# Second layer's edge list regrouped to one chunk per group, with new PSUM pair rotation and batched tile-index loads

A Trainium2 kernel in raw Bass, reviewed for correctness before it was run.

## The reference

~~~python
import numpy as np
import jax
import jax.numpy as jnp
def _softmax(x, axis=-1):
    return jax.nn.softmax(x, axis=axis)
def _gelu(x):
    return jax.nn.gelu(x, approximate=True)
def _silu(x):
    return jax.nn.silu(x)
def _sigmoid(x):
    return jax.nn.sigmoid(x)
def _layernorm(x, axis=-1, eps=1e-05):
    m = jnp.mean(x, axis=axis, keepdims=True)
    v = jnp.var(x, axis=axis, keepdims=True)
    return (x - m) / jnp.sqrt(v + eps)
def _scatter_add(tgt, idx, src, axis=0):
    return tgt.at[idx].add(src)
def _segment_sum(src, seg, n):
    return jax.ops.segment_sum(src, seg, n)
kernel_name = 'mk_gnn_resnorm_d2_gnn_r8_466ef2'
def setup_inputs(seed: int=0):
    np.random.seed(seed)
    _w = jnp.asarray
    def _rec_inputs():
        import jax
        import jax.numpy as jnp
        _gk = jax.random.key(seed)
        x = -0.0002117 + 1 * jax.random.normal(jax.random.fold_in(_gk, 1), (6250, 512), jnp.float32)
        _s = jax.random.randint(jax.random.fold_in(_gk, 2), (50000,), 0, 6250, jnp.int32)
        _d = jax.random.randint(jax.random.fold_in(_gk, 3), (50000,), 0, 6250, jnp.int32)
        _loop = jnp.arange(6250, dtype=jnp.int32)
        src = jnp.concatenate([_s, _d, _loop])
        dst = jnp.concatenate([_d, _s, _loop])
        _o = jnp.argsort(dst, stable=True)
        src = src[_o]
        dst = dst[_o]
        return (x, src, dst)
    x, src, dst = _rec_inputs()
    def _L0_gnn_setup():
        import jax, jax.numpy as jnp
        import numpy as np
        N_NODES = 6250
        key = jax.random.key(seed)
        ks = jax.random.split(key, 5)
        d_in, d_out = (512, 512)
        n_edges = 100000
        x = jax.random.normal(ks[0], (N_NODES, d_in), dtype=jnp.float32)
        edge_index = jax.random.randint(ks[1], (2, n_edges), 0, N_NODES, dtype=jnp.int64)
        s = 1.0 / np.sqrt(d_in)
        W_l = jax.random.uniform(ks[2], (d_out, d_in), dtype=jnp.float32, minval=-s, maxval=s)
        b_l = jax.random.uniform(ks[3], (d_out,), dtype=jnp.float32, minval=-s, maxval=s)
        W_r = jax.random.uniform(ks[4], (d_out, d_in), dtype=jnp.float32, minval=-s, maxval=s)
        return {'x': x, 'edge_index': edge_index, 'W_l': W_l, 'b_l': b_l, 'W_r': W_r}
    _L0_gnn_all = _L0_gnn_setup()
    _L0_gnn_in = {k: v for k, v in _L0_gnn_all.items() if k in ('W_l', 'b_l', 'W_r')}
    del _L0_gnn_all
    def _L1_gnn_setup():
        import jax, jax.numpy as jnp
        import numpy as np
        N_NODES = 1250
        N_EDGES = 20000
        DIM = 512
        LN_EPS = 1e-05
        key = jax.random.key(seed)
        ks = jax.random.split(key, 6)
        scale = 1.0 / np.sqrt(DIM)
        h = jax.random.normal(ks[0], (N_NODES, DIM), dtype=jnp.float32)
        edge_index = jax.random.randint(ks[1], (2, N_EDGES), 0, N_NODES, dtype=jnp.int32)
        W_self = jax.random.normal(ks[2], (DIM, DIM), dtype=jnp.float32) * scale
        b_self = jnp.zeros((DIM,), dtype=jnp.float32)
        W_neigh = jax.random.normal(ks[3], (DIM, DIM), dtype=jnp.float32) * scale
        b_neigh = jnp.zeros((DIM,), dtype=jnp.float32)
        ln_gamma = jnp.ones((DIM,), dtype=jnp.float32)
        ln_beta = jnp.zeros((DIM,), dtype=jnp.float32)
        return {'h': h, 'edge_index': edge_index, 'W_self': W_self, 'b_self': b_self, 'W_neigh': W_neigh, 'b_neigh': b_neigh, 'ln_gamma': ln_gamma, 'ln_beta': ln_beta}
    _L1_gnn_all = _L1_gnn_setup()
    _L1_gnn_in = {k: v for k, v in _L1_gnn_all.items() if k in ('W_self', 'b_self', 'W_neigh', 'b_neigh', 'ln_gamma', 'ln_beta')}
    del _L1_gnn_all
    return {'x': x, 'src': src, 'dst': dst, 'L0_gnn_W_l': _L0_gnn_in['W_l'], 'L0_gnn_b_l': _L0_gnn_in['b_l'], 'L0_gnn_W_r': _L0_gnn_in['W_r'], 'L1_gnn_W_self': _L1_gnn_in['W_self'], 'L1_gnn_b_self': _L1_gnn_in['b_self'], 'L1_gnn_W_neigh': _L1_gnn_in['W_neigh'], 'L1_gnn_b_neigh': _L1_gnn_in['b_neigh'], 'L1_gnn_ln_gamma': _L1_gnn_in['ln_gamma'], 'L1_gnn_ln_beta': _L1_gnn_in['ln_beta']}
def reference(x, src, dst, L0_gnn_W_l, L0_gnn_b_l, L0_gnn_W_r, L1_gnn_W_self, L1_gnn_b_self, L1_gnn_W_neigh, L1_gnn_b_neigh, L1_gnn_ln_gamma, L1_gnn_ln_beta):
    import jax
    import jax.numpy as jnp
    def _L0_gnn_ref(x, edge_index, W_l, b_l, W_r):
        import jax, jax.numpy as jnp
        import numpy as np
        N_NODES = 6250
        x_l = x @ W_l.T + b_l
        src, dst = (edge_index[0], edge_index[1])
        agg = jax.ops.segment_sum(x_l[src], dst, num_segments=N_NODES)
        deg = jax.ops.segment_sum(jnp.ones_like(src, dtype=x.dtype), dst, num_segments=N_NODES)
        out_l = agg / jnp.maximum(deg, 1.0)[:, None]
        out_r = x @ W_r.T
        return out_l + out_r
    def _L1_gnn_ref(h, edge_index, W_self, b_self, W_neigh, b_neigh, ln_gamma, ln_beta):
        import jax, jax.numpy as jnp
        import numpy as np
        N_NODES = 1250
        N_EDGES = 20000
        DIM = 512
        LN_EPS = 1e-05
        n = h.shape[0]
        src = edge_index[0]
        dst = edge_index[1]
        msg = h[dst] @ W_neigh.T + b_neigh
        neigh = jax.ops.segment_sum(msg, src, num_segments=n)
        deg = jax.ops.segment_sum(jnp.ones(src.shape, h.dtype), src, num_segments=n)
        deg = jnp.maximum(deg, 1.0)
        neigh = neigh / deg[:, None]
        out = jax.nn.relu(h @ W_self.T + b_self + neigh)
        x = h + out
        mean = jnp.mean(x, axis=-1, keepdims=True)
        var = jnp.mean(jnp.square(x - mean), axis=-1, keepdims=True)
        return (x - mean) * jax.lax.rsqrt(var + LN_EPS) * ln_gamma + ln_beta
    edge_index = jnp.stack([src, dst])
    x = _layernorm(x + _L0_gnn_ref(x, edge_index, L0_gnn_W_l, L0_gnn_b_l, L0_gnn_W_r), axis=-1)
    x = _layernorm(x + _L1_gnn_ref(x, edge_index, L1_gnn_W_self, L1_gnn_b_self, L1_gnn_W_neigh, L1_gnn_b_neigh, L1_gnn_ln_gamma, L1_gnn_ln_beta), axis=-1)
    return x
_drawn_inputs = setup_inputs
def setup_inputs(seed=0):
    import zlib
    import numpy as np
    out = dict(_drawn_inputs(seed))
    spreads = {'L1_gnn_b_self': (0.0, 0.268),
     'L1_gnn_b_neigh': (0.0, 0.27),
     'L1_gnn_ln_gamma': (1.0, 0.2),
     'L1_gnn_ln_beta': (0.0, 0.1)}
    factors = {}
    for name, (base, spread) in spreads.items():
        noise = np.random.default_rng([zlib.crc32(name.encode()), seed]).standard_normal(out[name].shape)
        drawn = base * np.exp(spread * noise) if base else spread * noise
        out[name] = jnp.asarray(drawn.astype(out[name].dtype))
    for name, factor in factors.items():
        out[name] = (out[name] * factor).astype(out[name].dtype)
    return out
~~~

## The kernel before

This version passed the check below.

Parts that the change does not touch are left out, as marked.

~~~python
import concourse.bass as bass
from concourse import mybir
from contextlib import ExitStack
P = 128
def gnn_two_layers(nc, x, src, dst, w_l_t, b_l, w_r_t, w_self_t, b_self, w_neigh_t, b_neigh, gamma, beta, out):
    f32, f16, bf16, i32 = mybir.dt.float32, mybir.dt.float16, mybir.dt.bfloat16, mybir.dt.int32
    ALU, ACT, AX = mybir.AluOpType, mybir.ActivationFunctionType, mybir.AxisListType
    ds = bass.ds
    N, D = x.shape
    E = src.shape[0]
    T = -(-N // P)
    LAST = N - (T - 1) * P
    KC = D // P
    U = 16
    H = U // 2
    EC = -(-(-(-E // P)) // U) * U
    EFULL, EREST = E // EC, E - E // EC * EC
    GROUP = (2, 2)
    GROUPS = [-(-(-(-E // (P * g)) + T - 1) * g // U) * U // g for g in GROUP]
    assert all((E + T * (P * g - 1)) // (P * g) <= n for n, g in zip(GROUPS, GROUP))
    CHUNKS = [n * g for n, g in zip(GROUPS, GROUP)]
    WIN = P * GROUP[0]
    NWIN = -(-E // WIN)
    WB = 4
    WP = NWIN // WB
    WREST = E - (NWIN - 1) * WIN
    assert WB * WP == NWIN and GROUPS[0] <= 512 and NWIN + T - 1 <= GROUPS[0]
    CW = max(CHUNKS)
    EPS = 1e-5
    GB = 8
    SB = 8
    PB = 4
    TW = 2 * D + 4
    XS = 14
    HS = 10
    assert D ** 0.5 * 2 ** HS < 65504
    BATCH = 7
    NOWHERE = 8191
    assert NOWHERE // P >= T
    assert T % BATCH == 0 and BATCH <= GB
    ctx = ExitStack()
    with ctx:
        def sb(name, shape, dt):
            return ctx.enter_context(nc.sbuf_tensor(name, shape, dt))
        def sem(name):
            return ctx.enter_context(nc.semaphore(name))
        tri = sb("tri", [P, P], f32)
        ones = sb("ones", [P, P], f32)
        ident = sb("ident", [P, P], f32)
        iota_node = sb("iota_node", [P, P], f16)
        iota_chunk = sb("iota_chunk", [P, CW], f16)
        iota_bin = sb("iota_bin", [P, T], f32)
        eps = sb("eps", [P, 1], f32)
        zeros = sb("zeros", [P, D + 1], f32)
        edges = sb("edges", [P, 2, EC], i32)
        flat = sb("flat", [P, 6 * EC], f32)
        inta, intb = (flat[:, k * EC:(k + 1) * EC].bitcast(i32) for k in (0, 1))
        val1, val2, run, pos = (flat[:, k * EC:(k + 1) * EC] for k in (2, 3, 4, 5))
        hi, lo = run, pos
        W4 = "p (b j) -> p b j"
        win_i = [flat[0:WP, k * WB * WIN:(k + 1) * WB * WIN].rearrange(W4, b=WB).bitcast(i32) for k in (0, 1)]
        win_f = [flat[0:WP, k * WB * WIN:(k + 1) * WB * WIN].rearrange(W4, b=WB) for k in (2, 3)]
        win_t = flat[0:WP, 4 * WB * WIN:4 * WB * WIN + WB * P].rearrange(W4, b=WB)
        binf = sb("binf", [P, EC], f16)
        nchi = sb("nchi", [T, 1], i32)
        nch = sb("nch", [T, 1], f32)
        base = sb("base", [T, 1], f32)
        cs_col = sb("cs_col", [T, 1], f32)
        tri_mark = sb("tri_mark", [P, P], bf16)
        unit = sb("unit", [P, 2 * T - 1], bf16)
        past_bins = sb("past_bins", [T, 1], f32)
        w_ti = sb("w_ti", [WP, 2, WB], i32)
        w_tf = sb("w_tf", [WP, 2, WB], f32)
        w_n = sb("w_n", [WP, WB], f32)
        w_0 = sb("w_0", [WP, WB], f32)
        w_1 = sb("w_1", [WP, WB], f32)
        w_d = sb("w_d", [WP, WB], f32)
        bad = sb("bad", [P, 1], f32)
        unsorted = sb("unsorted", [1, 1], i32)
        spot = sb("spot", [P, 2 * PB, P], f16)
        put1 = sb("put1", [P, PB, P], f16)
        put2 = sb("put2", [P, PB, P], f16)
        where = sb("where", [P, PB, CW], f16)
        w_hot = where[0:WP, :, :].bitcast(f32).rearrange("p a c -> p (a c)")[:, 0:WB * GROUPS[0]].rearrange(
            "p (b c) -> p b c", b=WB)
        MB = PB
        RB = (3, 2)
        ACT_CLEARS = 4
        RANKING = CHUNKS[0] // U - EC // U
        RIDE = U // GROUP[0]
        AHEAD = T - RANKING * RIDE
        assert 1 <= AHEAD <= MB
        HC = EC // 2
        MARK = 2.0 ** 18
        assert P * CW < MARK and T <= 64 and HC <= 512 and P * CW // 2 <= 60000
        mask = [where[:, k, 0:EC] for k in range(MB)]
        count_of, ahead = flat[0:T, 4 * EC:5 * EC], flat[0:T, 0:EC]
        start_i, part_i = (flat[0:T, k * EC:(k + 1) * EC].bitcast(i32) for k in (5, 1))
        start_hi, start_lo = (flat[0:T, 0:EC].bitcast(f16)[:, k * EC:(k + 1) * EC] for k in (0, 1))
        g_idx = [sb(f"g_idx{l}", [P, CHUNKS[l]], i32) for l in range(2)]
        g_loc = [sb(f"g_loc{l}", [P, CHUNKS[l]], f32) for l in range(2)]
        g_tile = [sb(f"g_tile{l}", [1, CHUNKS[0]], i32) for l in range(2)]
        dst_next = g_idx[1][:, 0:EC]
        past = g_loc[1][0:T, :]
        idx_ring = sb("idx_ring", [P, 2 * U], i32)
        loc_ring = sb("loc_ring", [P, 2 * U], f32)
        lo_ring = sb("lo_ring", [P, U], f16)
        hi_ring = sb("hi_ring", [P, U], f32)
        rows = sb("rows", [P, GB, TW], f16)
        onehot = sb("onehot", [P, SB, P], bf16)
        HB = 4
        apart = sb("apart", [P, 2 * HB, P], f16)
        row_unit = sb("row_unit", [P, 1], f32)
        PAIR = [0, 1, 2, 0, 1, 2, 0, 1]
        G1 = GROUP[1]
        assert len(PAIR) * G1 == U and CHUNKS[1] % (2 * U) == 0
        def pair_before(q):
            return next(d for d in range(1, len(PAIR) + 1) if PAIR[(q - d) % len(PAIR)] == PAIR[q])
        wide = flat[:, D:7 * D].bitcast(f16)
        rest = edges[:, :, :].bitcast(f16).rearrange("p a c -> p (a c)")
        rows1 = [rows[:, k, :] for k in range(GB)] + [wide[:, k * TW:(k + 1) * TW] for k in range(5)]
        rows1 += [g_loc[0][:].bitcast(f16)[:, 0:TW], g_idx[0][:].bitcast(f16)[:, 0:TW], rest[:, 4 * D:4 * D + TW]]
        assert len(rows1) == U and 5 * TW <= 12 * D and 4 * D + TW <= 4 * EC
        hot1 = [onehot[:, 4 * k:4 * k + 4, :] for k in range(2)] + [a[:, :, :].bitcast(bf16) for a in (put1, put2)]
        acc = sb("acc", [P, T, D + 1], f32)
        rdeg = sb("rdeg", [P, T], f32)
        has = sb("has", [P, T], f32)
        top = sb("top", [P, T], f32)
        scale = sb("scale", [P, T], f32)
        inv = sb("inv", [P, T], f32)
        tail = sb("tail", [P, T, 2], f32)
        w_a = sb("w_a", [P, KC, D], f32)
        w_b = sb("w_b", [P, KC, D], f32)
        pick = [w[0:T, :, :].rearrange("p k n -> p (k n)").bitcast(f16).rearrange("p (b m) -> p b m", m=P) for w in (w_a, w_b)]
        PICK = 2 * KC * D // P
        vec = [where[:, :, :].bitcast(f32).rearrange("p a c -> p (a c)")[:, k * D:(k + 1) * D] for k in range(3)]
        vec += [edges[:, :, :].bitcast(f32).rearrange("p a c -> p (a c)")[:, k * D:(k + 1) * D] for k in range(2)]
        OB = 4
        plain = rows[:, :, :].rearrange("p b w -> p (b w)")
        own = plain[:, 0:2 * OB * D].bitcast(f32).rearrange("p (b d) -> p b d", b=OB)
        res = plain[:, 2 * OB * D:2 * (OB + 2) * D].bitcast(f32).rearrange("p (b d) -> p b d", b=2)
        assert 2 * (OB + 2) * D <= 6 * TW
        res_tab = rows[:, 6:8, :]
        mean_nb = flat[:, 0:2 * D].rearrange("p (b d) -> p b d", b=2)
        t_nb = flat[:, 2 * D:4 * D].rearrange("p (b d) -> p b d", b=2)
        t_own = flat[:, 4 * D:6 * D].rearrange("p (b d) -> p b d", b=2)
        r, y = flat[:, 6 * D:7 * D], flat[:, 7 * D:8 * D]
        hin, uout, h_t = (flat[:, k * D:(k + 1) * D] for k in (8, 7, 0))
        part_t = [flat[:, 0:D], flat[:, D:2 * D], w_b[:, 2, :], w_b[:, 3, :]]
        junk = [a[:, :, :].rearrange("p a c -> p (a c)").bitcast(bf16) for a in (put1, put2)]
# ... lines 151 to 164 left out
        ps = ctx.enter_context(nc.psum_tensor("ps", [P, 8, 512], f32))
        tables = [nc.dram_tensor(f"table{l}", [T * P, TW], f16, kind="Internal").ap() for l in range(2)]
        h_dram = nc.dram_tensor("h_scratch", [T * P, D], f32, kind="Internal").ap()
        u_dram = nc.dram_tensor("u_scratch", [T * P, D], f32, kind="Internal").ap()
        hb_dram = nc.dram_tensor("hb_scratch", [T * P, D], f32, kind="Internal").ap()
# ... lines 170 to 196 left out
        for l in range(2):
            for name in ("mask", "used", "max", "cs", "cscol", "cscp", "past", "starts", "tile", "spot", "where", "put", "placed",
                         "list"):
                lists[l][name] = sem(f"s_{name}{l}")
# ... lines 201 to 249 left out
        XG = 12
        def chunk0(layer):
            return layer * CHUNKS[0]
        def group0(layer):
            return layer * GROUPS[0]
        def slot_tiles(slots, k):
            return (T - 1 - k) // slots + 1
        def stored(layer, t, k):
            n = (t - k) // 2 + 1
            return 32 * n if layer == 0 else 32 * slot_tiles(2, k) + 16 * n
        def loaded(layer, t, k):
            return 16 * (layer * slot_tiles(OB, k) + (t - k) // OB + 1)
        def over_tiles(eng, body):
            for t in range(OB):
# ... lines 264 to 269 left out
        def mod2(t, k):
            return k % 2
        FULL16 = EFULL // 16 * 16
        @block.sync
        def _(sp):
# ... lines 275 to 297 left out
            for layer in range(2):
# ... lines 299 to 307 left out
                def load(t, k, n=P):
                    sp.dma_start(own[0:n, k, :], source[ds(t * P, n), :] if not isinstance(t, int)
                                 else source[t * P:t * P + n, :]).then_inc(s_own[k], 16)
                    if layer == 1:
                        sp.dma_start(u_in[k], u_dram[ds(t * P, P), :] if not isinstance(t, int)
                                     else u_dram[t * P:t * P + P, :]).then_inc(s_uin[k], 16)
                        sp.dma_start(hb[:, k, :], hb_dram[ds(t * P, P), :] if not isinstance(t, int)
                                     else hb_dram[t * P:t * P + P, :]).then_inc(s_hbin[k], 16)
                def tile(t, k):
                    rows_of = (lambda a: a[t * P:t * P + n, :]) if isinstance(t, int) else (lambda a: a[ds(t * P, n), :])
                    if layer == 0:
# ... lines 319 to 322 left out
                    else:
# ... lines 324 to 328 left out
                        sp.dma_start(rows_of(target), res[0:n, k % 2, :]).then_inc(s_st[k % 2], 16)
                        return
                    if not isinstance(t, int) or t + OB < T:
                        last = isinstance(t, int) and t + OB == T - 1
                        load(t + OB, k, LAST if last else P)
                if layer == 1:
# ... lines 335 to 360 left out
                    sp.wait_ge(s_hst, 16 * T)
                sp.wait_ge(s_mm, chunk0(layer) + CHUNKS[layer])
                for t in range(OB):
                    load(t, t)
                if layer == 0:
                    sp.wait_ge(lists[1]["placed"], EC)
                    for n, a in enumerate((b_l, b_self, b_neigh, gamma, beta)):
                        sp.dma_start(vec[n], a.rearrange("(o d) -> o d", o=1).to_broadcast([P, D])).then_inc(s_vec, 16)
                over_tiles(sp, tile)
            for k in range(2):
                sp.wait_ge(s_st[k], stored(1, T - 1 - (T - 1 - k) % 2, k))
        @block.gpsimd
        def _(pool):
            nc.gpsimd.iota(iota_node[:], pattern=[[1, P]], base=0, channel_multiplier=0,
                           allow_small_or_imprecise_dtypes=True).then_inc(s_iota, 1)
            nc.gpsimd.iota(iota_chunk[:], pattern=[[1, CW]], base=0, channel_multiplier=0,
                           allow_small_or_imprecise_dtypes=True).then_inc(s_iota, 1)
            nc.gpsimd.iota(iota_bin[:], pattern=[[1, T]], base=0, channel_multiplier=0,
# ... lines 379 to 395 left out
            def tails(i, first=False):
                for k in range(BATCH):
                    if not first:
                        pool.wait_ge(s_tab[k], 16 * i)
                    nc.gpsimd.tensor_copy(rows[:, k, 2 * D:2 * D + 4].bitcast(i32),
                                          tail[:, ds(BATCH * i + k, 1), :].rearrange("p o c -> p (o c)").bitcast(i32)).then_inc(s_tail, 1)
            tails(0, first=True)
            with pool.Fori(1, T // BATCH) as i:
                tails(i)
            for layer in range(2):
# ... lines 406 to 416 left out
                def gathers(i, first=False):
                    for k in range(U):
                        if k % H == 0:
                            pool.wait_ge(s_idx, (layer * CHUNKS[0]) // H + 2 * i + k // H + 1)
                        if not (first and k < GB):
                            used = chunk0(layer) + U * i + k - GB + 1
# ... lines 423 to 445 left out
                if layer == 0:
                    gathers(0, first=True)
                    with pool.Fori(1, CHUNKS[0] // U) as i:
                        gathers(i)
                else:
                    pool.wait_ge(s_mm, chunk0(1))
                    far_gathers(0, first=True)
                    with pool.Fori(1, CHUNKS[1] // (2 * U)) as i:
                        far_gathers(i)
            pool.wait_ge(s_deg, 2)
# ... lines 456 to 466 left out
        def _(dve):
            V = nc.vector
# ... lines 469 to 506 left out
            for b in range(WB):
                V.tensor_scalar(win_t[:, b, :], ones[0:WP, :], w_d[:, b:b + 1], None, ALU.mult)
                link(V.tensor_scalar(w_hot[:, b, :], iota_chunk[0:WP, 0:GROUPS[0]], w_0[:, b:b + 1], None, ALU.is_ge))
                V.scalar_tensor_tensor(w_hot[:, b, :], iota_chunk[0:WP, 0:GROUPS[0]], w_1[:, b:b + 1],
                                       w_hot[:, b, :], ALU.is_lt, ALU.mult).then_inc(s_whot, 1)
            dve.wait_ge(s_flag, 2)
            V.tensor_scalar(unsorted[:], ps[0:1, 0, 64:65], 1.0, None, ALU.min).then_inc(s_flag, 1)
            group = "p (c g) -> p c g"
            def maxima(k0, k1):
                for k in range(k0, k1):
                    tiles = slice(k * XG, min((k + 1) * XG, T))
                    dve.wait_ge(s_x[k], 16)
                    link(V.tensor_reduce(top[:, tiles], acc[:, tiles, 0:D], AX.X, ALU.max, apply_absolute_value=True))
            maxima(0, 2)
            dve.wait_ge(s_win, 1)
            tile_of = pos[:, 0:GROUPS[0]]
            link(V.tensor_tensor(tile_of, ps[:, 1, 0:GROUPS[0]], iota_chunk[:, 0:GROUPS[0]], ALU.add))
            link(V.tensor_scalar(tile_of, tile_of, float(T - 1), 0.0, ALU.min, ALU.max))
            link(V.tensor_copy(g_tile[0][:, 0:GROUPS[0]], tile_of[0:1, :]))
            for s in range(2):
                link(V.tensor_copy(g_idx[0][:].rearrange(group, g=2)[:, :, s], ps[:, 2 + s, 0:GROUPS[0]]))
                link(V.scalar_tensor_tensor(g_loc[0][:].rearrange(group, g=2)[:, :, s], tile_of, -float(P),
                                            ps[:, 4 + s, 0:GROUPS[0]], ALU.mult, ALU.add))
            def make_mask(s, n, b):
                if n >= MB:
                    dve.wait_ge(s["used"], n - MB + 1)
                V.tensor_scalar(mask[n % MB], binf[:], iota_bin[:, b:b + 1], None, ALU.is_equal).then_inc(s["mask"], 1)
            def bin_starts(layer):
                key, other, s = edges[:, 1 - layer, :], edges[:, layer, :], lists[layer]
                g = GROUP[layer]
                link(V.tensor_scalar(inta, key, 7, None, ALU.arith_shift_right))
                link(V.tensor_copy(binf[:], inta))
                for b in range(MB):
                    make_mask(s, b, b)
                link(V.tensor_scalar(inta, other, 3, None, ALU.arith_shift_right))
                link(V.tensor_copy(val1, inta))
                link(V.tensor_scalar(inta, other, 7, 8, ALU.bitwise_and, ALU.logical_shift_left))
                link(V.tensor_scalar(intb, key, 127, None, ALU.bitwise_and))
                link(V.scalar_tensor_tensor(val2, inta, 1.0, intb, ALU.add, ALU.add))
                for b in range(MB, T):
                    make_mask(s, b, b)
                dve.wait_ge(s["used"], T)
                halves = "p (h c) -> p h c"
                link(V.tensor_copy(count_of.rearrange(halves, h=2), ps[0:T, 6:8, 0:HC]))
                link(V.tensor_tensor_scan(ahead, count_of, count_of, 0.0, ALU.add, ALU.bypass))
                link(V.tensor_scalar(nchi[:], ahead[:, EC - 1:EC], float(P * g - 1), None, ALU.add))
                link(V.tensor_scalar(nchi[:], nchi[:], 7 + g - 1, None, ALU.arith_shift_right))
                V.tensor_copy(nch[:], nchi[:]).then_inc(s["cs"], 1)
                for b in range(MB):
                    make_mask(s, T + b, b)
                dve.wait_ge(s["cscol"], 1)
                V.tensor_copy(cs_col[:], ps[0:T, 6, 0:1]).then_inc(s["cscp"], 1)
                dve.wait_ge(s["cscp"], 1)
                V.tensor_scalar(past, iota_chunk[0:T, :], cs_col[:, 0:1], None, ALU.is_ge).then_inc(s["past"], 1)
                link(V.tensor_scalar(base[:], cs_col[:], float(P * g), None, ALU.mult))
                link(V.scalar_tensor_tensor(start_i, ahead, base[:, 0:1], count_of, ALU.add, ALU.subtract))
                link(V.tensor_scalar(part_i, start_i, 7, 6, ALU.arith_shift_right, ALU.logical_shift_left))
                link(V.tensor_copy(start_hi, part_i))
                link(V.tensor_scalar(part_i, start_i, 127, None, ALU.bitwise_and))
                V.tensor_scalar(start_lo, part_i, 0.5, None, ALU.mult).then_inc(s["starts"], 1)
                dve.wait_ge(s["starts"], 1)
                link(V.memset(pos, MARK - 1.0))
                dve.wait_ge(s["tile"], 1)
                n = GROUPS[layer]
                half = n // 2
                V.tensor_copy(g_tile[layer][:, 0:n].rearrange("p (h c) -> p h c", h=2),
                              ps[0:1, 6:8, 0:half]).then_inc(s["list"], 1)
            def bin_rank(layer, b):
                s = lists[layer]
                halves = "p (h c) -> p h c"
                dve.wait_ge(s["used"], T + b + 1)
                if b:
                    dve.wait_ge(s["max"], b)
                at = 2 * (b % RB[layer])
                V.tensor_tensor(pos.rearrange(halves, h=2), pos.rearrange(halves, h=2), ps[:, at:at + 2, 0:HC],
                                ALU.max).then_inc(s["max"], 1)
                if b + MB < T:
                    make_mask(s, T + b + MB, b + MB)
            def places(layer):
                dve.wait_ge(lists[layer]["max"], T)
                link(V.tensor_scalar(inta, pos, -MARK, None, ALU.add))
                link(V.tensor_scalar(intb, inta, 7, None, ALU.arith_shift_right))
                link(V.tensor_copy(hi, intb))
                link(V.tensor_scalar(intb, inta, 127, None, ALU.bitwise_and))
                link(V.tensor_copy(lo, intb))
            def unpack(layer):
                s, n = lists[layer], CHUNKS[layer]
                dve.wait_ge(s["placed"], EC)
                halves = "p (h c) -> p h c"
                v2i, v2h = (flat[:, k:k + n].bitcast(i32) for k in ((6 * D, 6 * D + n) if layer else (0, 1024)))
                link(V.tensor_copy(v2i.rearrange(halves, h=2), ps[:, 2:4, 0:n // 2]))
                link(V.tensor_scalar(v2h, v2i, 8, None, ALU.arith_shift_right))
# ... lines 599 to 602 left out
            dve.wait_ge(s_flag, 3)
            flag = dve.value_load(unsorted[0:1, 0:1], min_val=0, max_val=1)
            with dve.If(flag > 0):
                outer, steps[0], chain[0] = steps[0], 0, v_gen
# ... lines 607 to 610 left out
                def bin_column(c, k, first=False):
# ... lines 612 to 617 left out
                    V.tensor_scalar(put2[:, k, :], iota_node[:], lo[:, ds(col, 1)], val2[:, ds(col, 1)],
                                    ALU.is_equal, ALU.mult)
                    V.tensor_scalar(where[:, k, 0:CHUNKS[0]], iota_chunk[:, 0:CHUNKS[0]], hi[:, ds(col, 1)], None,
                                    ALU.is_equal).then_inc(s["where"], 1)
                for k in range(PB):
# ... lines 623 to 630 left out
            link(V.tensor_scalar(top[:], top[:], 2.0 ** -60, None, ALU.max))
            link(V.tensor_scalar(top[:].bitcast(i32), top[:].bitcast(i32), 0x7F800000, None, ALU.bitwise_and))
            link(V.tensor_scalar(scale[:], top[:], 2.0 ** -XS, None, ALU.mult))
            V.reciprocal(inv[:], scale[:]).then_inc(s_scale, 1)
# ... lines 635 to 657 left out
            def add(layer, i, q, first=False):
                g = GROUP[layer]
                done = group0(layer) + U // g * i + q
                tile = dve.value_load(g_tile[layer][0:1, ds(U // g * i + q, 1)], min_val=0, max_val=T - 1)
                if not (first and q == 0):
                    dve.wait_ge(s_acc, done)
                dve.wait_ge(s_mm, chunk0(layer) + U * i + g * (q + 1))
                part = ps[:, 4 + 2 * (q % 2):6 + 2 * (q % 2), :].rearrange("p b c -> p (b c)")[:, 0:D + 1]
                tile_acc = acc[:, ds(tile, 1), :].rearrange("p o d -> p (o d)")
                V.tensor_tensor(tile_acc, tile_acc, part, ALU.add).then_inc(s_acc, 1)
            def spots(i, k, first):
# ... lines 669 to 683 left out
                if not (first and k < PB):
                    dve.wait_ge(s["placed"], col - PB + 1)
                V.tensor_scalar(where[:, k % PB, 0:CHUNKS[1]], iota_chunk[:, 0:CHUNKS[1]], hi_ring[:, k:k + 1], None,
                                ALU.is_equal).then_inc(s["where"], 1)
            def evict(t):
                dve.wait_ge(s_lproj, t + 1)
                if not (isinstance(t, int) and t == 0):
                    dve.wait_ge(s_lst, 16 * t)
                V.tensor_tensor(uout, ps[:, 1, :], vec[1], ALU.add).then_inc(s_lev, 1)
            def add_beta(t):
                dve.wait_ge(s_lin, 16 * (t + 1))
                if not (isinstance(t, int) and t == 0):
                    dve.wait_ge(s_hst, 16 * t)
                V.tensor_tensor(hbout, hin, vec[4], ALU.add).then_inc(s_lhb, 1)
            def chunks(layer, i, first=False, last=False, place=None, rank=False):
                g = GROUP[layer]
                for k in range(U):
                    if k % H == 0 and not (first and layer == 0 and k == 0):
                        dve.wait_ge(s_hot, chunk0(layer) + U * i + k)
                    if k == 0:
                        hand_over(layer, i, 1)
                        dve.wait_ge(s_idx, (layer * CHUNKS[0]) // H + 2 * i + 1)
                    if k == H and not last:
                        hand_over(layer, i + 1, 0)
                        dve.wait_ge(s_idx, (layer * CHUNKS[0]) // H + 2 * i + 2)
                    if place is not None:
                        spots(place, k, isinstance(place, int) and place == 0)
                    hot(layer, i, k, first and layer == 0)
                    if rank and k % g == g - 1:
                        bin_rank(1, AHEAD + RIDE * i + k // g)
                    if k % g == 0 and k // g >= 2:
                        add(layer, i, k // g - 2, first and layer == 0)
                    elif k % g == 0 and not first:
                        add(layer, i - 1, U // g - 2 + k // g)
                if last:
                    add(layer, i, U // g - 2)
                    add(layer, i, U // g - 1)
            def hand_batch(j, slot):
                V.tensor_scalar(loc_ring[:, slot * H:slot * H + H], g_loc[1][:, ds(j * H, H)], -1.0, None, ALU.mult)
                V.tensor_copy(idx_ring[:, slot * H:slot * H + H], g_idx[1][:, ds(j * H, H)]).then_inc(s_idx, 1)
            def add_group(i, q):
                n = 2 * len(PAIR) * i + q
                tile = dve.value_load(g_tile[1][0:1, ds(n, 1)], min_val=0, max_val=T - 1)
                dve.wait_ge(s_acc, group0(1) + n)
                dve.wait_ge(s_mm, chunk0(1) + G1 * (n + 1))
                pair = PAIR[q % len(PAIR)]
                part = ps[:, 2 + 2 * pair:4 + 2 * pair, :].rearrange("p b c -> p (b c)")[:, 0:D + 1]
                tile_acc = acc[:, ds(tile, 1), :].rearrange("p o d -> p (o d)")
                V.tensor_tensor(tile_acc, tile_acc, part, ALU.add).then_inc(s_acc, 1)
            def adds(i, last=False, side=(None, None), beside=(None, None)):
                for q in range(2 * len(PAIR)):
                    b = G1 * q // H
                    if G1 * q % H == 0 and not (last and b >= 2):
                        hand_batch(2 * U // H * i + b + 2, (b + 2) % 4)
                    if q % len(PAIR) == 2 and beside[q // len(PAIR)] is not None:
                        add_beta(beside[q // len(PAIR)])
                    if q % len(PAIR) == len(PAIR) - 1 and side[q // len(PAIR)] is not None:
                        evict(side[q // len(PAIR)])
                    add_group(i, q)
            for layer in range(2):
                iters = CHUNKS[layer] // U
                if layer == 0:
                    dve.wait_ge(s_zero, 7)
                    for i in range(RANKING):
                        chunks(0, i, first=(i == 0), rank=True)
                    places(1)
                    chunks(0, RANKING, place=0)
                    with dve.Fori(1, EC // U - 1) as c:
                        chunks(0, c + RANKING, place=c)
                    chunks(0, iters - 1, last=True, place=EC // U - 1)
                else:
                    dve.wait_ge(s_hot, CHUNKS[0])
                    dve.wait_ge(s_mm, CHUNKS[0])
                    for j in range(2):
                        hand_batch(j, j)
                    dve.wait_ge(s_zero, 7 + T)
                    adds(0, side=(None, 0), beside=(0, 1))
                    with dve.Fori(1, T // 2) as i:
                        adds(i, side=(2 * i - 1, 2 * i), beside=(2 * i, 2 * i + 1))
                    adds(T // 2, side=(T - 2, T - 1), beside=(T - 1, None))
                    with dve.Fori(T // 2 + 1, iters // 2 - 1) as i:
                        adds(i)
                    adds(iters // 2 - 1, last=True)
                dve.wait_ge(s_acc, group0(layer) + GROUPS[layer])
                link(V.tensor_scalar(rdeg[:], acc[:, :, D], 1.0, None, ALU.max))
                link(V.tensor_scalar(has[:], acc[:, :, D], 1.0, None, ALU.min))
                V.reciprocal(rdeg[:], rdeg[:]).then_inc(s_deg, 1)
                if layer == 0:
                    unpack(1)
                    dve.wait_ge(s_vec, 16 * 5)
                    for k in range(2):
                        V.memset(res_tab[:, k, 2 * D:2 * D + 2].bitcast(f32), 2.0 ** -HS)
                        V.memset(res_tab[:, k, 2 * D + 2:2 * D + 4].bitcast(bf16), 2.0 ** HS)
                if layer == 1:
                    break
                begun, per = steps[0], 6
                def tile(t, k):
                    steps[0] = begun + t * per
                    part, slot = ps[:, 4 + 2 * (k % 2), :], k % 2
# ... lines 783 to 800 left out
                    if isinstance(t, int):
                        assert steps[0] == begun + (t + 1) * per, (steps[0], begun, t)
                over_tiles(dve, tile)
            def since(count, t, n):
                if not (isinstance(t, int) and t < n):
# ... lines 806 to 852 left out
        def _(pe):
            def mm(*args, **kw):
                return nc.tensor.matmul(*args, skip_group_check=True, **kw)
            pe.wait_ge(s_const, 4)
            pe.wait_ge(s_flag, 1)
# ... lines 858 to 864 left out
            for bank, lhs in ((1, win_t), (2, win_f[0]), (3, win_f[0]), (4, win_f[1]), (5, win_f[1])):
                at = bank % 2 * P if bank > 1 else 0
                for b in range(WB):
                    last = mm(ps[:, bank, 0:GROUPS[0]], lhs[:, b, at:at + P], w_hot[:, b, :],
                              start=(b == 0), stop=(b == WB - 1))
            last.then_inc(s_win, 1)
            def prepare(layer):
# ... lines 872 to 881 left out
                mm(ps[0:T, 6, 0:1], tri[0:T, 0:T], nch[:], start=True, stop=True).then_inc(s["cscol"], 1)
                pe.wait_ge(s["past"], 1)
                half = GROUPS[layer] // 2
                for b in range(2):
                    last = mm(ps[0:1, 6 + b, 0:half], past_bins[:, 0:1], past[:, b * half:(b + 1) * half],
                              start=True, stop=True)
                last.then_inc(s["tile"], 1)
                pe.wait_ge(s["starts"], 1)
                for b in range(AHEAD if layer else T):
# ... lines 891 to 907 left out
            def place(layer, col, k, start=False, stop=False):
                s, half = lists[layer], CHUNKS[layer] // 2
                pe.wait_ge(s["where"], col + 1)
                if layer:
# ... lines 912 to 917 left out
            pe.wait_ge(s_flag, 3)
            flag = pe.value_load(unsorted[0:1, 0:1], min_val=0, max_val=1)
            with pe.If(flag > 0):
                prepare(0)
# ... lines 922 to 944 left out
            def sums(layer, i, first=False, placing=None, rank=False):
                g = GROUP[layer]
                for k in range(U):
                    if placing is not None:
# ... lines 949 to 964 left out
            def row_sums(i, first=False, turn=(None, None), product=(None, None)):
                for r in range(2):
                    for k in range(U):
# ... lines 968 to 970 left out
                        if k % HB == 0:
                            pe.wait_ge(s_hot, chunk0(1) + n + HB)
                        pe.wait_ge(s_row[k], (16 * (chunk0(1) // GB) if k < GB else 0) + 16 * (2 * i + r + 1))
                        if k % G1 == 0 and not (first and r == 0 and q < 3):
                            pe.wait_ge(s_acc, group0(1) + 2 * len(PAIR) * i + len(PAIR) * r + q - pair_before(q) + 1)
                        start, stop = k % G1 == 0, k % G1 == G1 - 1
                        lhs, row = hot1[k // HB][:, k % HB, :], rows1[k]
# ... lines 978 to 985 left out
            for layer in range(2):
# ... lines 987 to 994 left out
                else:
# ... lines 996 to 1001 left out
                    with pe.Fori(T // 2 + 1, iters // 2) as i:
                        row_sums(i)
                pe.wait_ge(s_acc, group0(layer) + GROUPS[layer])
                if layer == 1:
                    break
                pe.wait_ge(s_w, 32)
                def turn(t, k):
# ... lines 1009 to 1017 left out
                    last.then_inc(s_tr, 1)
                def tile(t, k):
                    g = layer * T + t
                    if not (isinstance(t, int) and t == T - 1):
# ... lines 1022 to 1054 left out
        def _(act):
# ... lines 1056 to 1114 left out
            def turned(t, k):
# ... lines 1116 to 1119 left out
                nc.scalar.activation(t_own[:, k % 2, :], ps[:, 7, :], ACT.Copy).then_inc(s_tc, 1)
            def tile(t, k):
                if not (isinstance(t, int) and t + 2 >= T):
                    mean(t + 2, k)
# ... lines 1124 to 1136 left out
            def hots(i, first=False, turn=(None, None)):
                for j in range(2 * U // HB):
# ... lines 1139 to 1141 left out
                    if not (first and j < 2):
                        act.wait_ge(s_hot, chunk0(1) + n - HB)
                    for k in range(HB):
                        last = nc.scalar.activation(apart[:, at + k, :], iota_node[:], ACT.Abs,
                                                    bias=loc_ring[:, HB * j + k:HB * j + k + 1])
                    last.then_inc(s_apart, 1)
                    act.wait_ge(s_mm, chunk0(1) + n + HB - U)
                    act.wait_ge(s_apart, 2 * U // HB * i + j + 1)
                    nc.scalar.activation(hot1[j % (U // HB)], apart[:, at:at + HB, :], ACT.Relu,
                                         bias=row_unit[:], scale=-2.0 ** -HS).then_inc(s_hot, HB)
                    if j in (1, 5) and turn[j // 4] is not None:
                        side_turned(turn[j // 4])
# ... lines 1154 to 1201 left out
def kernel(x, src, dst, L0_gnn_W_l, L0_gnn_b_l, L0_gnn_W_r, L1_gnn_W_self, L1_gnn_b_self, L1_gnn_W_neigh,
# ... lines 1203 to 1212 left out
    for name, a in given:
        a = np.ascontiguousarray(a)
        arrays[f"in_{name}"] = a
        args.append(nc.dram_tensor(f"in_{name}", a.shape, mybir.dt.from_np(a.dtype), kind="ExternalInput").ap())
    out = nc.dram_tensor("out_0", arrays["in_x"].shape, mybir.dt.float32, kind="ExternalOutput").ap()
# ... lines 1218 to 1221 left out
~~~

## The change

The second layer pads each node tile's edge list to a multiple of 128 instead of 256, so its list shrinks from 928 chunks to 896 and fewer padded rows are gathered and multiplied. Each chunk becomes its own PSUM group, so the three-pair bank rotation is rewritten for sixteen groups per half. VectorE now adds one partial sum per chunk. The tile numbers it needs are loaded four at a time, so that their latency no longer sits in front of every add.

~~~diff
--- before.py
+++ after.py
@@ -14,10 +14,10 @@
     U = 16
     H = U // 2
     EC = -(-(-(-E // P)) // U) * U
     EFULL, EREST = E // EC, E - E // EC * EC
-    GROUP = (2, 2)
-    GROUPS = [-(-(-(-E // (P * g)) + T - 1) * g // U) * U // g for g in GROUP]
+    GROUP = (2, 1)
+    GROUPS = [-(-(-(-E // (P * g)) + T - 1) * g // n) * n // g for g, n in zip(GROUP, (U, 2 * U))]
     assert all((E + T * (P * g - 1)) // (P * g) <= n for n, g in zip(GROUPS, GROUP))
     CHUNKS = [n * g for n, g in zip(GROUPS, GROUP)]
     WIN = P * GROUP[0]
     NWIN = -(-E // WIN)
@@ -98,9 +98,9 @@
         start_i, part_i = (flat[0:T, k * EC:(k + 1) * EC].bitcast(i32) for k in (5, 1))
         start_hi, start_lo = (flat[0:T, 0:EC].bitcast(f16)[:, k * EC:(k + 1) * EC] for k in (0, 1))
         g_idx = [sb(f"g_idx{l}", [P, CHUNKS[l]], i32) for l in range(2)]
         g_loc = [sb(f"g_loc{l}", [P, CHUNKS[l]], f32) for l in range(2)]
-        g_tile = [sb(f"g_tile{l}", [1, CHUNKS[0]], i32) for l in range(2)]
+        g_tile = [sb(f"g_tile{l}", [1, CW], i32) for l in range(2)]
         dst_next = g_idx[1][:, 0:EC]
         past = g_loc[1][0:T, :]
         idx_ring = sb("idx_ring", [P, 2 * U], i32)
         loc_ring = sb("loc_ring", [P, 2 * U], f32)
@@ -110,9 +110,9 @@
         onehot = sb("onehot", [P, SB, P], bf16)
         HB = 4
         apart = sb("apart", [P, 2 * HB, P], f16)
         row_unit = sb("row_unit", [P, 1], f32)
-        PAIR = [0, 1, 2, 0, 1, 2, 0, 1]
+        PAIR = [0, 1, 2, 0, 1, 2, 0, 1, 2, 0, 1, 2, 0, 1, 2, 1]
         G1 = GROUP[1]
         assert len(PAIR) * G1 == U and CHUNKS[1] % (2 * U) == 0
         def pair_before(q):
             return next(d for d in range(1, len(PAIR) + 1) if PAIR[(q - d) % len(PAIR)] == PAIR[q])
@@ -556,9 +556,9 @@
                     make_mask(s, T + b, b)
                 dve.wait_ge(s["cscol"], 1)
                 V.tensor_copy(cs_col[:], ps[0:T, 6, 0:1]).then_inc(s["cscp"], 1)
                 dve.wait_ge(s["cscp"], 1)
-                V.tensor_scalar(past, iota_chunk[0:T, :], cs_col[:, 0:1], None, ALU.is_ge).then_inc(s["past"], 1)
+                V.tensor_scalar(past, iota_chunk[0:T, 0:CHUNKS[1]], cs_col[:, 0:1], None, ALU.is_ge).then_inc(s["past"], 1)
                 link(V.tensor_scalar(base[:], cs_col[:], float(P * g), None, ALU.mult))
                 link(V.scalar_tensor_tensor(start_i, ahead, base[:, 0:1], count_of, ALU.add, ALU.subtract))
                 link(V.tensor_scalar(part_i, start_i, 7, 6, ALU.arith_shift_right, ALU.logical_shift_left))
                 link(V.tensor_copy(start_hi, part_i))
@@ -720,11 +720,12 @@
                     add(layer, i, U // g - 1)
             def hand_batch(j, slot):
                 V.tensor_scalar(loc_ring[:, slot * H:slot * H + H], g_loc[1][:, ds(j * H, H)], -1.0, None, ALU.mult)
                 V.tensor_copy(idx_ring[:, slot * H:slot * H + H], g_idx[1][:, ds(j * H, H)]).then_inc(s_idx, 1)
-            def add_group(i, q):
+            def load_tile(i, q):
+                return dve.value_load(g_tile[1][0:1, ds(2 * len(PAIR) * i + q, 1)], min_val=0, max_val=T - 1)
+            def add_group(i, q, tile):
                 n = 2 * len(PAIR) * i + q
-                tile = dve.value_load(g_tile[1][0:1, ds(n, 1)], min_val=0, max_val=T - 1)
                 dve.wait_ge(s_acc, group0(1) + n)
                 dve.wait_ge(s_mm, chunk0(1) + G1 * (n + 1))
                 pair = PAIR[q % len(PAIR)]
                 part = ps[:, 2 + 2 * pair:4 + 2 * pair, :].rearrange("p b c -> p (b c)")[:, 0:D + 1]
@@ -734,13 +735,15 @@
                 for q in range(2 * len(PAIR)):
                     b = G1 * q // H
                     if G1 * q % H == 0 and not (last and b >= 2):
                         hand_batch(2 * U // H * i + b + 2, (b + 2) % 4)
+                    if q % HB == 0:
+                        tiles = [load_tile(i, q + k) for k in range(HB)]
                     if q % len(PAIR) == 2 and beside[q // len(PAIR)] is not None:
                         add_beta(beside[q // len(PAIR)])
                     if q % len(PAIR) == len(PAIR) - 1 and side[q // len(PAIR)] is not None:
                         evict(side[q // len(PAIR)])
-                    add_group(i, q)
+                    add_group(i, q, tiles[q % HB])
             for layer in range(2):
                 iters = CHUNKS[layer] // U
                 if layer == 0:
                     dve.wait_ge(s_zero, 7)
~~~

## The check

The check is the build for the chip, then a run in the instruction-level simulator with its race detector on. The run must end, and the outputs must be finite and agree with the reference within bounds. The ways it can end:

A. it passes
B. a data race: two accesses to the same memory (SBUF, PSUM or DRAM) that nothing orders, a PSUM bank conflict among them
C. a semaphore race: a wait that different increments can meet, or an increment or clear that is not ordered with a wait and can change what the wait sees
D. deadlock or hang: instructions wait on each other for ever, whether the build finds the cycle, the simulator stops, or the run times out
E. NaN or inf turns up in an output or on the way
F. wrong values: finite, but they differ from the reference by more than the check allows
G. a read of memory that was never written or still holds another tile's data, or an access out of bounds
H. the build refuses the kernel: no space, an operand or instruction that the hardware rules do not allow, or a check of the builder such as low-precision accumulation
I. the chip stops the program with an error

## The review, before the run

**Sizes.** E = 106250, T = 49 and EC = 832.
- Layer 0 keeps 464 groups and 928 chunks.
- Layer 1: ceil(E/128) + 48 = 879, rounded up to 32, gives 896 groups and 896 chunks. The bound (106250 + 49·127)//128 = 878 fits.
- CW stays 928, so `where`, `w_hot` (4·464 = 1856 f32, an exact fit) and `iota_chunk` keep their sizes.
- RANKING = 6, RIDE = 8 and AHEAD = 1 depend on layer 0 only.

**Shapes of shrunken buffers.**
- `g_idx[1]` and `g_loc[1]` become [128, 896], and `dst_next` needs 832 of that.
- `past` is 896 wide, and its producer now reads `iota_chunk[0:T, 0:CHUNKS[1]]`.
- In `prepare(1)` each half is 448 columns, within one bank. `prepare(0)` uses 2·232 of the 896.
- `g_tile[1]` holds 928 and is filled to 896.
- `unpack(1)` uses flat 3072..3968 and 3968..4864, within 4992.

**List construction.** `nchi` shifts by 7 for g = 1, and `base` multiplies by 128. Positions reach at most 114688, below MARK. `start_hi` reaches at most 57344 in steps of 64, which is exact in f16. Groups past the last real one get tile 48. Their entries are empty slots of the kind that padding already produced before the change.

**Trip counts, layer 1.**
- `iters` = 56.
- `adds` runs i = 0, 1..23, 24, 25..26 and 27, which is 28 trips of 32 chunks.
- The visible PE tail, `pe.Fori(T // 2 + 1, iters // 2)`, runs 25..27, and the pool runs 28 trips.
- Hand batches: 2 + 28·4 − 2 = 112 = 896/8. The last batch is j = 111, ending at column 896.
- `load_tile` reaches at most index 895.
- The final `s_acc` is 464 + 896, which matches the waits.

**PSUM pairs.** With G1 = 1, every chunk starts and stops its own group.
- `pair_before` gives 4, 2, 4 for q = 0, 1, 2, then 3 up to q = 14, and 2 for q = 15.
- PE waits for `s_acc` at G − d + 1, so the previous user of that pair has been added before `start` overwrites it.
- The unguarded first three chunks use three different pairs. They wait on `s_row`, and those gathers need the finished second table, so the layer-0 readers of banks 2–7 should be done.
- VectorE reads only after `dve.wait_ge(s_mm, chunk0(1) + G1 * (n + 1))`. Different pairs are different banks, which is what the Trainium skill's PSUM page asks for when engines overlap.

**Ring reuse.** Batch 4i+b+2 overwrites batch 4i+b−2 at q = 8b. The preceding add has already waited for every chunk of batch 4i+b−1. The spacing in chunks is the same as before.

**Accumulator.** `dve.wait_ge(s_acc, group0(1) + n)` still serialises successive adds into the same `acc` tile.

**Batched loads.** `tiles` is refreshed when `q % HB == 0` and indexed by `q % HB`, and 32 is divisible by 4. `g_tile[1]` is not rewritten in this phase. The first load already ran ahead of `add_group`'s waits, so the hoist drops no ordering. Four loaded values are now live together, which is a mild rise in register pressure.

**Side work: the place that deserves the least trust.**
- `add_beta` moves from 4 chunks into a half to 2. While VectorE stalls there, PE can now finish only up to k = 4 of that half; before, it could finish up to k = 9.
- That would deadlock if the load of `hin` for tile t needed PE work later in the same half.
- ACT calls `side_turned` after the first eight hots of a half. The previous tile's transpose lies in the previous half.
- VectorE has already waited for every chunk of that previous half, so the load can proceed.
- `evict` sits before q = 15. PE can issue all sixteen chunks by then, since chunk 15 needs only group 13 added. The product it waits for is reachable.
- The exact positions of transpose and product lie in omitted lines, so some doubt remains.

**Numerics.** The same products are summed, with pairs now combined by fp32 adds in SBUF instead of in PSUM.

Chances: A 0.81, B 0.03, C 0.02, D 0.05, E 0.01, F 0.03, G 0.01, H 0.03, I 0.01.

Forecast: A

## The result

The version passed the check. It also gave the right result on a Trainium2 chip.

## Which parts matter

Each of these was run through the same check:

- the change without its part at lines 18 to 19 (from `GROUP = (2, 2)`) of the kernel before: was refused by the build ("AssertionError:  /   line 1221, in kernel: gnn_two_layers(nc, *args, out) /   line 116, in gnn_two_layers: assert len(PAIR) * G1 == U and CHUNKS[1] % (2 * U) == 0")
- the change without its part at lines 102 to 102 (from `g_tile = [sb(f"g_tile{l}", [1, CHUNKS[0]], i32) for l in range(2)]`) of the kernel before: passed the check
- the change without its part at lines 560 to 560 (from `V.tensor_scalar(past, iota_chunk[0:T, :], cs_col[:, 0:1], None, ALU.is`) of the kernel before: was refused by the build ("AssertionError: tensor_scalar free size mismatch: AP[0] has 896 elements per partition, AP[1] has 928 elements per partition /   line 1221, in kernel: gnn_two_layers(nc, *args, out) /   line 466, in gnn_two_layers: @block.vector")

## Why

The change holds because nearly every count in the second layer is derived from `G1`, `len(PAIR)` and `CHUNKS[1]`, and the few places that were not were edited to match.

**List size.** E = 106250 gives 831 chunks of 128. Adding T − 1 = 48 makes 879, and rounding to 2·U = 32 makes 896 groups and chunks. Rounding to U as before would give 880, and 880 % 32 = 16, so the assertion on `CHUNKS[1] % (2 * U)` would refuse it (not run). The run without the part at lines 18 to 19 shows the coupling. Under (2, 2), `len(PAIR) * G1` is 32 instead of 16, and the build refused at that assertion.

**Shrunken buffer.** `past` is `g_loc[1][0:T, :]`, now 896 wide, while `iota_chunk` keeps CW = 928 columns. Without the slice `iota_chunk[0:T, 0:CHUNKS[1]]` the build refused 896 against 928 elements. The `g_tile` edit does nothing at these sizes. CW and `CHUNKS[0]` are both 928, and the version without it passed.

**PSUM pairs.** With G1 = 1, `start, stop = k % G1 == 0, k % G1 == G1 - 1` makes every chunk a complete group. PE waits for `s_acc` at 464 + n − `pair_before(q)` + 1, which means the previous user of that pair has been added. The distances are 4, 2, 4 for q = 0, 1, 2, then 3, and 2 for q = 15. `pair_before` counts these distances correctly across the wrap of the list.

The first three chunks skip this wait, which is safe among themselves because the first three entries of `PAIR` differ. A list beginning 0, 1, 0 would let the third chunk overwrite an unadded sum (not run). VectorE reads a group's sum only after `dve.wait_ge(s_mm, chunk0(1) + G1 * (n + 1))`. Successive pairs lie in different banks, as the Trainium skill's PSUM page asks of overlapping engines.

**Trips.** `adds` runs i = 0, 1..23, 24, 25..26 and 27, which is 28 trips of 32 groups, or 896. The final `s_acc` value is 464 + 896 = 1360, the value PE and VectorE wait for.

**Rings.** At q = 8b, `hand_batch` overwrites batch 4i+b−2. The add just before, where there is one, waited for all matmuls through batch 4i+b−1, so those gathers and one-hots have been consumed.

**Tile loads.** `tiles` is refilled every HB = 4 groups, and 32 is a multiple of 4. The largest index is 32·27 + 31 = 895. The old load of a group also stood before that group's own `s_acc` and `s_mm` waits. The hoist moves three loads of each four ahead of earlier groups' waits as well, which is harmless because nothing shown rewrites `g_tile[1]` during the adds.

**List arithmetic.** The shift `7 + g - 1` equals log2(128·g) for g = 1 and g = 2 only. At g = 4 it would shift by 10 instead of 9 (not run). In the second layer `start_hi` reaches at most 57344 in steps of 64, which f16 holds exactly.

**Not settled.** `add_beta` moved from chunk 4 of a half to chunk 2. Its freedom from deadlock rests on lines left out above, and the passing run is the evidence for it. The new `PAIR` and the batched loads were not removed one at a time. The drawn inputs are sorted by `dst`, so the `flag > 0` branches were probably not entered; no run above is shown to exercise unsorted edges. Nothing shown says whether the change is faster.

## On a chip

This version also gave the right result on a Trainium2 chip, so the simulator pass is backed by a run on hardware. That does not prove every interleaving safe: the Trainium skill's PSUM page says that overlapping accesses to one bank and quadrant go wrong without the hardware stalling them, so the safety of the pair rotation rests on the `s_mm` and `s_acc` waits in the code and, for the three chunks that skip the `s_acc` wait, on ordering that lies partly in lines left out.

## The review in hindsight

The forecast of A was right. The deciding step was the pair-by-pair count, "`pair_before` gives 4, 2, 4 for q = 0, 1, 2, then 3 up to q = 14, and 2 for q = 15", joined to the 28 trips of 32 groups on VectorE, GpSimd and the visible PE tail. Together they settled the guarded PSUM reuse and the semaphore totals as far as the printed code shows them.

The side-work paragraph also held up. With `add_beta` at q = 2, adds 0 and 1 are done, so PE can reach k = 4 and stops at k = 5. Naming this as the place of least trust was fair, since the positions of the transpose and product are in omitted lines.

Two points could have been sharper. The review noted that `g_tile[1]` holds 928, but not that this equals its old size, so that edit changes nothing here; the run without it confirmed this. It checked `nchi` for g = 1 without saying that the shift `7 + g - 1` is right only for group sizes 1 and 2. Neither affects the forecast.

## What to carry to other kernels

When a group size changes, recompute the padded count, its rounding and every loop total, and look for operands that mix a shrunken buffer with one that keeps the old width. The run without the `past` slice was refused for exactly that mismatch, 896 against 928. For a new PSUM rotation, work out the reuse distance at every position, across the wrap and for unguarded first uses. Assertions that tie the rotation length to the group size are worth keeping, as the refused mix of old grouping and new rotation shows.
